# Doubling the pass-2 word buffers from four to eight slots, with the extra slots in ring_z and the pass-2 loops regrouped by eight

A Trainium2 kernel in raw Bass, reviewed for correctness before it was run.

## The reference

~~~python
import numpy as np
import jax
import jax.numpy as jnp
def _softmax(x, axis=-1):
    return jax.nn.softmax(x, axis=axis)
def _gelu(x):
    return jax.nn.gelu(x, approximate=True)
def _silu(x):
    return jax.nn.silu(x)
def _sigmoid(x):
    return jax.nn.sigmoid(x)
def _layernorm(x, axis=-1, eps=1e-5):
    m = jnp.mean(x, axis=axis, keepdims=True)
    v = jnp.var(x, axis=axis, keepdims=True)
    return (x - m) / jnp.sqrt(v + eps)
def _scatter_add(tgt, idx, src, axis=0):
    return tgt.at[idx].add(src)
def _segment_sum(src, seg, n):
    return jax.ops.segment_sum(src, seg, n)
kernel_name = 'mk_conv_preact_d2_conv_nchw512_25efb1'
def setup_inputs(seed: int = 0):
    np.random.seed(seed)
    _w = jnp.asarray
    def _rec_inputs():
        import jax
        import jax.numpy as jnp
        _gk = jax.random.key(seed)
        x = -0.0001546 + 1 * jax.random.normal(jax.random.fold_in(_gk, 1), (2048, 512, 8, 8), jnp.float32)
        return x
    x = _rec_inputs()
    def _L0_conv_setup():
        import jax, jax.numpy as jnp
        import numpy as np
        _TERMS = [(0, 0, 0, 1), (0, 1, 1, 1), (0, 2, 2, 1), (0, 3, 3, 1), (0, 4, 4, -1), (0, 5, 5, -1), (0, 6, 6, -1), (0, 7, 7, -1), (1, 0, 1, 1), (1, 1, 0, 1), (1, 2, 4, -1), (1, 3, 5, 1), (1, 4, 2, 1), (1, 5, 3, -1), (1, 6, 7, -1), (1, 7, 6, -1), (2, 0, 2, 1), (2, 1, 4, 1), (2, 2, 0, 1), (2, 3, 6, -1), (2, 4, 1, -1), (2, 5, 7, 1), (2, 6, 3, 1), (2, 7, 5, -1), (3, 0, 3, 1), (3, 1, 5, -1), (3, 2, 6, 1), (3, 3, 0, 1), (3, 4, 7, -1), (3, 5, 1, -1), (3, 6, 2, -1), (3, 7, 4, 1), (4, 0, 4, 1), (4, 1, 2, 1), (4, 2, 1, -1), (4, 3, 7, 1), (4, 4, 0, 1), (4, 5, 6, -1), (4, 6, 5, 1), (4, 7, 3, -1), (5, 0, 5, 1), (5, 1, 3, -1), (5, 2, 7, 1), (5, 3, 1, 1), (5, 4, 6, 1), (5, 5, 0, 1), (5, 6, 4, -1), (5, 7, 2, -1), (6, 0, 6, 1), (6, 1, 7, -1), (6, 2, 3, -1), (6, 3, 2, 1), (6, 4, 5, -1), (6, 5, 4, 1), (6, 6, 0, 1), (6, 7, 1, 1), (7, 0, 7, 1), (7, 1, 6, 1), (7, 2, 5, -1), (7, 3, 4, 1), (7, 4, 3, 1), (7, 5, 2, -1), (7, 6, 1, 1), (7, 7, 0, 1)]
        def _clifford_table():
            T = np.zeros((8, 8, 8), dtype=np.float32)
            for k, p, q, s in _TERMS:
                T[k, p, q] = s
            return jnp.asarray(T)
        _T = _clifford_table()
        key = jax.random.key(seed)
        k1, k2 = jax.random.split(key)
        C_in, C_out = (8, 8)
        x = jax.random.normal(k1, (4096, 512, C_in, 8), dtype=jnp.float32)
        weight = jax.random.normal(k2, (C_out, C_in, 8), dtype=jnp.float32) * C_in ** (-0.5)
        bias = jnp.zeros((C_out, 8), dtype=jnp.float32)
        return {'x': x, 'weight': weight, 'bias': bias}
    _L0_conv_all = _L0_conv_setup()
    _L0_conv_in = {k: v for k, v in _L0_conv_all.items() if k in ('weight', 'bias', )}
    del _L0_conv_all
    def _L1_conv_setup():
        import jax, jax.numpy as jnp
        import numpy as np
        from jax import lax
        EPS = 1e-05
        GROUPS = 16
        def _batchnorm(x, gamma, beta):
            m = jnp.mean(x, axis=(0, 2, 3), keepdims=True)
            v = jnp.mean((x - m) ** 2, axis=(0, 2, 3), keepdims=True)
            xhat = (x - m) * lax.rsqrt(v + EPS)
            return xhat * gamma[None, :, None, None] + beta[None, :, None, None]
        @jax.custom_vjp
        def binary_act(x):
            return jnp.sign(x)
        def _ba_fwd(x):
            return (jnp.sign(x), x)
        def _ba_bwd(x, g):
            return (jnp.clip(2.0 - 2.0 * jnp.abs(x), a_min=0.0) * g,)
        binary_act.defvjp(_ba_fwd, _ba_bwd)
        @jax.custom_vjp
        def binary_weight(w):
            return jnp.sign(w)
        def _bw_fwd(w):
            return (jnp.sign(w), w)
        def _bw_bwd(w, g):
            mask = jnp.logical_or(w >= 1.0, w <= -1.0)
            return (jnp.where(mask, 0.0, g),)
        binary_weight.defvjp(_bw_fwd, _bw_bwd)
        def _weight_scale(w):
            co = w.shape[0]
            wf = w.reshape(co, -1)
            bw = wf - jnp.mean(wf, axis=-1, keepdims=True)
            std = jnp.std(wf - jnp.mean(wf, axis=-1, keepdims=True), axis=-1, ddof=1, keepdims=True)
            bw = bw / std
            sw = jnp.mean(jnp.abs(bw), axis=-1).reshape(co, 1, 1, 1)
            return lax.stop_gradient(sw)
        key = jax.random.key(seed)
        ks = jax.random.split(key, 7)
        N, C, H, W = (64, 512, 32, 32)
        k = 3
        x = jax.random.normal(ks[0], (N, C, H, W), dtype=jnp.float32)
        conv_w = jax.random.normal(ks[1], (C, C // GROUPS, k, k), dtype=jnp.float32) * 0.1
        bn1_gamma = jnp.ones((C,), jnp.float32)
        bn1_beta = jnp.zeros((C,), jnp.float32)
        bn2_gamma = jnp.ones((C,), jnp.float32)
        bn2_beta = jnp.zeros((C,), jnp.float32)
        prelu_a = jnp.full((C,), 0.25, jnp.float32)
        return {'x': x, 'conv_w': conv_w, 'bn1_gamma': bn1_gamma, 'bn1_beta': bn1_beta, 'bn2_gamma': bn2_gamma, 'bn2_beta': bn2_beta, 'prelu_a': prelu_a}
    _L1_conv_all = _L1_conv_setup()
    _L1_conv_in = {k: v for k, v in _L1_conv_all.items() if k in ('conv_w', 'bn1_gamma', 'bn1_beta', 'bn2_gamma', 'bn2_beta', 'prelu_a', )}
    del _L1_conv_all
    return {
        "x": x,
        "L0_conv_weight": _L0_conv_in["weight"],
        "L0_conv_bias": _L0_conv_in["bias"],
        "L1_conv_conv_w": _L1_conv_in["conv_w"],
        "L1_conv_bn1_gamma": _L1_conv_in["bn1_gamma"],
        "L1_conv_bn1_beta": _L1_conv_in["bn1_beta"],
        "L1_conv_bn2_gamma": _L1_conv_in["bn2_gamma"],
        "L1_conv_bn2_beta": _L1_conv_in["bn2_beta"],
        "L1_conv_prelu_a": _L1_conv_in["prelu_a"],
    }
def reference(x, L0_conv_weight, L0_conv_bias, L1_conv_conv_w, L1_conv_bn1_gamma, L1_conv_bn1_beta, L1_conv_bn2_gamma, L1_conv_bn2_beta, L1_conv_prelu_a):
    import jax
    import jax.numpy as jnp
    def _L0_conv_ref(x, weight, bias):
        import jax, jax.numpy as jnp
        import numpy as np
        _TERMS = [(0, 0, 0, 1), (0, 1, 1, 1), (0, 2, 2, 1), (0, 3, 3, 1), (0, 4, 4, -1), (0, 5, 5, -1), (0, 6, 6, -1), (0, 7, 7, -1), (1, 0, 1, 1), (1, 1, 0, 1), (1, 2, 4, -1), (1, 3, 5, 1), (1, 4, 2, 1), (1, 5, 3, -1), (1, 6, 7, -1), (1, 7, 6, -1), (2, 0, 2, 1), (2, 1, 4, 1), (2, 2, 0, 1), (2, 3, 6, -1), (2, 4, 1, -1), (2, 5, 7, 1), (2, 6, 3, 1), (2, 7, 5, -1), (3, 0, 3, 1), (3, 1, 5, -1), (3, 2, 6, 1), (3, 3, 0, 1), (3, 4, 7, -1), (3, 5, 1, -1), (3, 6, 2, -1), (3, 7, 4, 1), (4, 0, 4, 1), (4, 1, 2, 1), (4, 2, 1, -1), (4, 3, 7, 1), (4, 4, 0, 1), (4, 5, 6, -1), (4, 6, 5, 1), (4, 7, 3, -1), (5, 0, 5, 1), (5, 1, 3, -1), (5, 2, 7, 1), (5, 3, 1, 1), (5, 4, 6, 1), (5, 5, 0, 1), (5, 6, 4, -1), (5, 7, 2, -1), (6, 0, 6, 1), (6, 1, 7, -1), (6, 2, 3, -1), (6, 3, 2, 1), (6, 4, 5, -1), (6, 5, 4, 1), (6, 6, 0, 1), (6, 7, 1, 1), (7, 0, 7, 1), (7, 1, 6, 1), (7, 2, 5, -1), (7, 3, 4, 1), (7, 4, 3, 1), (7, 5, 2, -1), (7, 6, 1, 1), (7, 7, 0, 1)]
        def _clifford_table():
            T = np.zeros((8, 8, 8), dtype=np.float32)
            for k, p, q, s in _TERMS:
                T[k, p, q] = s
            return jnp.asarray(T)
        _T = _clifford_table()
        wT = jnp.einsum('kpq,oip->oikq', _T.astype(weight.dtype), weight)
        out = jnp.einsum('oikq,biq->bok', wT, x.reshape(-1, *x.shape[-2:]))
        out = out.reshape(*x.shape[:-2], *out.shape[-2:])
        return out + bias
    def _L1_conv_ref(x, conv_w, bn1_gamma, bn1_beta, bn2_gamma, bn2_beta, prelu_a):
        import jax, jax.numpy as jnp
        import numpy as np
        from jax import lax
        EPS = 1e-05
        GROUPS = 16
        def _batchnorm(x, gamma, beta):
            m = jnp.mean(x, axis=(0, 2, 3), keepdims=True)
            v = jnp.mean((x - m) ** 2, axis=(0, 2, 3), keepdims=True)
            xhat = (x - m) * lax.rsqrt(v + EPS)
            return xhat * gamma[None, :, None, None] + beta[None, :, None, None]
        @jax.custom_vjp
        def binary_act(x):
            return jnp.sign(x)
        def _ba_fwd(x):
            return (jnp.sign(x), x)
        def _ba_bwd(x, g):
            return (jnp.clip(2.0 - 2.0 * jnp.abs(x), a_min=0.0) * g,)
        binary_act.defvjp(_ba_fwd, _ba_bwd)
        @jax.custom_vjp
        def binary_weight(w):
            return jnp.sign(w)
        def _bw_fwd(w):
            return (jnp.sign(w), w)
        def _bw_bwd(w, g):
            mask = jnp.logical_or(w >= 1.0, w <= -1.0)
            return (jnp.where(mask, 0.0, g),)
        binary_weight.defvjp(_bw_fwd, _bw_bwd)
        def _weight_scale(w):
            co = w.shape[0]
            wf = w.reshape(co, -1)
            bw = wf - jnp.mean(wf, axis=-1, keepdims=True)
            std = jnp.std(wf - jnp.mean(wf, axis=-1, keepdims=True), axis=-1, ddof=1, keepdims=True)
            bw = bw / std
            sw = jnp.mean(jnp.abs(bw), axis=-1).reshape(co, 1, 1, 1)
            return lax.stop_gradient(sw)
        res = x
        h = _batchnorm(x, bn1_gamma, bn1_beta)
        h = binary_act(h)
        sw = _weight_scale(conv_w)
        bw = binary_weight(conv_w) * sw
        h = lax.conv_general_dilated(h, bw, window_strides=(1, 1), padding=((1, 1), (1, 1)), feature_group_count=GROUPS, dimension_numbers=('NCHW', 'OIHW', 'NCHW'))
        h = _batchnorm(h, bn2_gamma, bn2_beta)
        h = h + res
        a = prelu_a[None, :, None, None]
        return jnp.where(h > 0, h, a * h)
    def _gn(v, G=32, eps=1e-5):
        B_, C_, H_, W_ = v.shape
        g = v.reshape(B_, G, C_ // G, H_, W_)
        m = jnp.mean(g, axis=(2, 3, 4), keepdims=True)
        s = jnp.var(g, axis=(2, 3, 4), keepdims=True)
        return ((g - m) / jnp.sqrt(s + eps)).reshape(v.shape)
    def _ln_c(v, eps=1e-6):
        m = jnp.mean(v, axis=1, keepdims=True)
        s = jnp.var(v, axis=1, keepdims=True)
        return (v - m) / jnp.sqrt(s + eps)
    def _ln_t(v, eps=1e-5):
        m = jnp.mean(v, axis=-1, keepdims=True)
        s = jnp.var(v, axis=-1, keepdims=True)
        return (v - m) / jnp.sqrt(s + eps)
    def _to_tokens(v):
        B_, C_, H_, W_ = v.shape
        return v.reshape(B_, C_, H_ * W_).transpose(0, 2, 1)
    def _from_tokens(t, like):
        B_, C_, H_, W_ = like.shape
        return t.transpose(0, 2, 1).reshape(B_, C_, H_, W_)
    x = x + _L0_conv_ref(_gn(x), L0_conv_weight, L0_conv_bias)
    x = x + _L1_conv_ref(_gn(x), L1_conv_conv_w, L1_conv_bn1_gamma, L1_conv_bn1_beta, L1_conv_bn2_gamma, L1_conv_bn2_beta, L1_conv_prelu_a)
    return x
_drawn_inputs = setup_inputs
def setup_inputs(seed=0):
    import zlib
    import numpy as np
    out = dict(_drawn_inputs(seed))
    spreads = {'L0_conv_bias': (0.0, 0.1),
     'L1_conv_bn1_gamma': (1.0, 0.598),
     'L1_conv_bn1_beta': (0.0, 0.1),
     'L1_conv_bn2_gamma': (1.0, 0.2),
     'L1_conv_bn2_beta': (0.0, 0.407),
     'L1_conv_prelu_a': (0.25, 0.6)}
    factors = {}
    for name, (base, spread) in spreads.items():
        noise = np.random.default_rng([zlib.crc32(name.encode()), seed]).standard_normal(out[name].shape)
        drawn = base * np.exp(spread * noise) if base else spread * noise
        out[name] = jnp.asarray(drawn.astype(out[name].dtype))
    for name, factor in factors.items():
        out[name] = (out[name] * factor).astype(out[name].dtype)
    return out
~~~

## The kernel before

This version passed the check below.

Parts that the change does not touch are left out, as marked.

~~~python
from contextlib import ExitStack
import numpy as np
import concourse.bass as bass
from concourse import mybir
ALU = mybir.AluOpType
ACT = mybir.ActivationFunctionType
F32 = mybir.dt.float32
F16 = mybir.dt.float16
BF16 = mybir.dt.bfloat16
I32 = mybir.dt.int32
U16 = mybir.dt.uint16
P = 128
C = 512
S = 64
SIDE = 8
J = C // P
NQ = 4
GC = 16
GROUPS = C // GC
SL = GC * S
FU = NQ * SL
UNIT = NQ * (P // GROUPS)
BANK = 512
PAIRS = GC // 2
HEAD = TAIL = 4
SLOTS = 4
EPS = 1e-5
ST = 6
TAPS = 9
CG = 32
IMG = 16
PACK = 1024.0
WORD = 64.0
OFFSET = float(CG * TAPS)
ROOT = 32.0
BATCH = 4
ON_DVE = 7
RANKS = 6 * 2 * NQ
SIGNS = ['++++----', '+++--+--', '+-+++--+', '+--++-+-', '+-+-++-+', '++---+++', '+++-+-+-', '++-++-++']
def clifford_terms():
    bits = [0, 1, 2, 4, 3, 5, 6, 7]
    table = np.zeros((8, 8, 8), np.float32)
    for k in range(8):
        for q in range(8):
            table[k, bits.index(bits[k] ^ bits[q]), q] = 1.0 if SIGNS[k][q] == "+" else -1.0
    return table
def two_layer_kernel(nc, x, w0, b0, conv_w, g1, be1, g2, be2, prelu_a, ident_in, quarter_in, clif_in, pick_in, route_in, out):
    N = x.shape[0]
    B = N // UNIT
    T2 = (B // 2) * J
    T3 = B
    assert B * UNIT == N and B % (2 * BATCH) == 0 and B > HEAD + TAIL
    xb = x.rearrange("(u n m) (g c) h w -> u (m g) n (c h w)", n=NQ, m=4, g=GROUPS)
    ob = out.rearrange("(u n m) (g c) h w -> u (m g) n (c h w)", n=NQ, m=4, g=GROUPS)
    y_dram = nc.dram_tensor("y_scratch", [B // 4, 4 * P * FU], F32).ap()
    h_dram = nc.dram_tensor("h_scratch", [B // 4, 2 * P * FU], I32).ap()
    y_unit = y_dram.rearrange("b (p c u f) -> b u p c f", p=P, c=GC, u=4)
    y_half = y_dram.rearrange("b (p a c d f) -> b a d p c f", p=P, a=2, c=GC // 2, d=2)
    h_half = h_dram.rearrange("b (p a c d f) -> b a d p c f", p=P, a=2, c=GC // 2, d=2)
    y_chan = y_dram.rearrange("b (v m k c d f) -> (b v) k d c m f", v=2, m=2, k=J, c=P, d=2)
    h_chan = h_dram.rearrange("b (v m k c f) -> (b v) k c m f", v=2, m=2, k=J, c=P)
    with ExitStack() as ctx:
        def sb(name, shape, dt=F32):
            return ctx.enter_context(nc.sbuf_tensor(name, shape, dt))
        def sem(name):
            return ctx.enter_context(nc.semaphore(name))
        ring_x = sb("ring_x", [P, SLOTS, FU])
        ring_z = sb("ring_z", [P, 2, FU])
        ring_y = sb("ring_y", [P, 2, FU])
        ring_g = sb("ring_g", [P, SLOTS, SL])
# ... lines 71 to 137 left out
        z_tup = early[:, 1024:1792].rearrange("p (s n c t) -> p s n c t", s=SLOTS, n=NQ, c=GC)
        late_16 = late[:, :, :].rearrange("p s f -> p (s f)").bitcast(F16)
        conv_wT = late_16[:, 0:J * TAPS * P].rearrange("p (k t f) -> p k t f", k=J, t=TAPS)
        frame = late_16[:, J * TAPS * P:J * TAPS * P + 2 * IMG * S].rearrange("p (k f) -> p k f", k=2)
        prep_y = ring_y[:, :, :].rearrange("p s f -> p (s f)")
        cw = prep_y[:, 0:J * CG * TAPS].rearrange("p (k f) -> p k f", k=J)
        cw_cent = prep_y[:, 2048:2048 + J * CG * TAPS].rearrange("p (k f) -> p k f", k=J)
        cw_sign = prep_y[:, 4096:4096 + J * TAPS * P // 2].bitcast(BF16).rearrange("p (k t f) -> p k t f", k=J, t=TAPS)
        clif = prep_y[0:S, 6912:6912 + 8 * P].rearrange("p (k f) -> p k f", k=8)
        psT = ctx.enter_context(nc.psum_tensor("psT", [P, 2, SL], F32))
        psV = ctx.enter_context(nc.psum_tensor("psV", [P, 2, SL], F32))
        h_acc = [psT[:, 0, :], psT[:, 1, :], psV[:, 0, :], psV[:, 1, :]]
        def y2_slot(s):
            return ring_x[:, s // 2, 2048 * (s % 2):2048 * (s % 2) + 2048]
        def word_slot(s):
            return ring_x[:, 2, 1024 * s:1024 * s + 1024].bitcast(I32)
        def sign_slot(s):
            return ring_x[:, 3, 1024 * s:1024 * s + 1024].bitcast(F16)
        def sign_half(s, e):
            return sign_slot(s).rearrange("p (r e f) -> p e r f", e=2, f=NQ * SIDE)[:, e]
        def y3_slot(s):
            return (ring_y if s < 2 else ring_z)[:, s % 2, :].rearrange("p (c e f) -> p e c f", e=2, c=8)
        def h3_slot(s):
            ring = ring_g if s < 2 else ring_gT
            return ring[:, 2 * (s % 2):2 * (s % 2) + 2, :].rearrange("p s f -> p (s f)").bitcast(I32)
        def t_slot(s):
            return ring_x[:, s, :].rearrange("p (c f) -> p c f", c=8)
        def relu_slot(m):
            return late[:, m // 4, BANK * (m % 4):BANK * (m % 4 + 1)]
        def sum_bank(m):
            return h_acc[m // 2][:, BANK * (m % 2):BANK * (m % 2 + 1)]
        def o_slot(s):
            return ring_x[:, 2 + s, :].rearrange("p (e n f) -> p e n f", e=2, n=NQ)
        def by_channel(tile, m):
            return tile.rearrange("p e n f -> p (e n) f")[:, :, S * m:S * (m + 1)]
        const_loaded = sem("const_loaded")
        cleared = sem("cleared")
# ... lines 175 to 206 left out
        pivoted = sem("pivoted")
        bn1_step = sem("bn1_step")
        bn1_mean = sem("bn1_mean")
        bn1_var = sem("bn1_var")
        bn1_pow = sem("bn1_pow")
        bn1_ready = sem("bn1_ready")
        bn1_routed = sem("bn1_routed")
        y2_loaded = [sem(f"y2_loaded{s}") for s in range(SLOTS)]
        signed = sem("signed")
        packed = sem("packed")
        conv_done = sem("conv_done")
        unpacked = sem("unpacked")
        h_counted = sem("h_counted")
        h_agged = sem("h_agged")
        h_kept = sem("h_kept")
        h_stored = [sem(f"h_stored{s}") for s in range(SLOTS)]
        bn2_step = sem("bn2_step")
        bn2_pow = sem("bn2_pow")
        bn2_ready = sem("bn2_ready")
        bn2_masked = sem("bn2_masked")
        bn2_routed = sem("bn2_routed")
        y3_loaded = [sem(f"y3_loaded{s}") for s in range(SLOTS)]
        h3_loaded = [sem(f"h3_loaded{s}") for s in range(SLOTS)]
        bn2_scaled = sem("bn2_scaled")
        gn_copied = sem("gn_copied")
        affine_done = sem("affine_done")
        relu_done = sem("relu_done")
        x1_rebuilt = sem("x1_rebuilt")
        combined = sem("combined")
        diag_done = sem("diag_done")
        fused = sem("fused")
        added = sem("added")
        out_stored = [sem(f"out_stored{s}") for s in range(2)]
        def rounds(eng, body, total, head=HEAD):
            loops = (total - head - TAIL) // SLOTS
            for c in range(head):
                body(0, c)
            with eng.Fori(0, loops) as i:
                for c in range(head, head + SLOTS):
                    body(i, c)
            for c in range(head, head + TAIL):
                body(loops, c)
        def from_round(i, c, n):
            return not (isinstance(i, int) and SLOTS * i + c < n)
        def until(i, c, n):
            return not (isinstance(i, int) and SLOTS * i + c >= n)
        def row(ap, b):
            if isinstance(b, int):
                return ap[b]
            one = ap[bass.ds(b, 1)]
            return one.rearrange("a p f -> (a p) f") if len(one.shape) == 3 else one.rearrange(
                "a p n f -> (a p) n f")
        N_CONST = 16
        SCALES = 8
        CELLS = 8
        BN2_VE = 18
        block = ctx.enter_context(nc.Block())
        @block.sync
        def _(sp):
            def load_x(i, c):
                s = c % SLOTS
                sp.dma_start(ring_x[:, s, :].rearrange("p (n f) -> p n f", n=NQ), row(xb, SLOTS * i + c)).then_inc(
                    x_loaded[s], 16)
            load_x(0, 0)
            for dst, src in ((ident[:, :], ident_in), (quarter[:, :], quarter_in), (clif, clif_in),
# ... lines 272 to 277 left out
                             (w0_sb[:, :], w0.rearrange("o i p -> (i p) o"))):
                sp.dma_start(dst, src, allow_slow_non_contiguous=True).then_inc(const_loaded, 16)
            sp.wait_ge(cleared, 1)
            sp.dma_start(brow[0:1, :], b0.rearrange("(a o) k -> a (o k)", a=1)).then_inc(const_loaded, 16)
            load_x(0, 1)
            for m in range(4):
                sp.dma_start(slope[GROUPS * m:GROUPS * (m + 1), :],
                             prelu_a.rearrange("(q j) -> q j", j=GC)).then_inc(const_loaded, 16)
            load_x(0, 2)
            def store_y(i, c):
                b = SLOTS * i + c
                sp.wait_ge(y_done, 4 * b + 4)
                sp.dma_start(row(y_unit[:, c % SLOTS], i + c // SLOTS), ring_y[:, c % 2, :].rearrange("p (c f) -> p c f", c=GC)).then_inc(
                    y_stored[c % 2], 16)
            def pass1(i, c):
                b = SLOTS * i + c
                if until(i, c, B - 3):
                    if from_round(i, c, 1):
                        sp.wait_ge(evicted, 4 * b)
                    load_x(i, c + 3)
                if from_round(i, c, 2):
                    store_y(i, c - 2)
            rounds(sp, pass1, B)
            def load_y2(i, c):
                s = c % SLOTS
                for d in range(2):
                    sp.dma_start(y2_slot(s).rearrange("p (m d f) -> p m d f", m=2, d=2)[:, :, d],
                                 row(y_chan[:, c % J, d], i + c // J)).then_inc(y2_loaded[s], 16)
            sp.wait_ge(evicted, 4 * (B - 2))
            sp.wait_ge(y_stored[0], 32)
            sp.wait_ge(y_stored[1], 32)
            for c in range(SLOTS):
                load_y2(0, c)
            loops1 = (B - SLOTS) // SLOTS
            store_y(loops1, SLOTS - 2)
            sp.wait_ge(y_last, NQ)
            sp.dma_start(y_unit[B // 4 - 1, SLOTS - 1], ring_y[:, 1, :].rearrange("p (c f) -> p c f", c=GC)).then_inc(y_stored[1], 16)
            for s in range(2):
                sp.wait_ge(y_stored[s], 16 * (B // 2))
            def store_h(i, c):
                t = SLOTS * i + c
                sp.wait_ge(unpacked, t + 1)
                sp.dma_start(row(h_chan[:, c % J], i + c // J),
                             word_slot(c % SLOTS).rearrange("p (m f) -> p m f", m=2)).then_inc(h_stored[c % SLOTS], 16)
            def pass2(i, c):
                t = SLOTS * i + c
                if until(i, c, T2 - SLOTS):
                    sp.wait_ge(signed, t + 1)
                    load_y2(i, c + SLOTS)
                if from_round(i, c, 3):
                    store_h(i, c - 3)
            rounds(sp, pass2, T2, 2 * HEAD)
            def load_3(i, c):
                s = c % SLOTS
                sp.dma_start(y3_slot(s).rearrange("p e c f -> p c e f"),
                             row(y_half[:, c % 2, c // 2 % 2], i + c // SLOTS).rearrange("p c (e f) -> p c e f", e=2)).then_inc(
                                 y3_loaded[s], 16)
                sp.dma_start(h3_slot(s).rearrange("p (c f) -> p c f", c=8),
                             row(h_half[:, c % 2, c // 2 % 2], i + c // SLOTS)).then_inc(h3_loaded[s], 16)
            for s in range(SLOTS):
                sp.wait_ge(h_stored[s], 32)
            loops2 = (T2 - SLOTS) // SLOTS
            for c in range(1, SLOTS):
                store_h(loops2, c)
                load_3(0, c - 1)
            load_3(0, SLOTS - 1)
            for s in range(SLOTS):
                sp.wait_ge(h_stored[s], 16 * (T2 // SLOTS))
            def store_out(i, c):
                half = c % 2
                for e in range(2):
                    sp.dma_start(row(ob, SLOTS * i + c // 2 * 2 + e)[:, :, 512 * half:512 * half + 512],
                                 o_slot(half)[:, e]).then_inc(out_stored[half], 16)
            def pass3(i, c):
                t = SLOTS * i + c
                if from_round(i, c, 1):
                    sp.wait_ge(added, 8 * t)
                    if until(i, c, T3 - 3):
                        load_3(i, c + 3)
                    store_out(i, c - 1)
            rounds(sp, pass3, T3)
            sp.wait_ge(added, 8 * T3)
            store_out((T3 - SLOTS) // SLOTS, SLOTS - 1)
            for s in range(2):
                sp.wait_ge(out_stored[s], 16 * T3)
        @block.gpsimd
        def _(pool):
# ... lines 365 to 389 left out
            def normalise_z(i, c, j):
                b, s = SLOTS * i + c, c % SLOTS
                if j == 0:
                    pool.wait_ge(u_small, b + 1)
                    if from_round(i, c, 2):
                        pool.wait_ge(y_stored[c % 2], 16 * (2 * i + c // 2))
                    pool.sem_inc(y_begun)
                pool.tensor_scalar(
                    ring_y[:, c % 2, :].rearrange("p (r n s) -> p n r s", r=GC, n=NQ)[:, j],
                    ring_z[:, c % 2, SL * j:SL * (j + 1)].rearrange("p (r s) -> p r s", r=GC),
                    u_r[:, s, j:j + 1], u_nm[:, s, j:j + 1], ALU.mult, ALU.add).then_inc(y_done, 1)
            def u_scale(i, c):
                b, s = SLOTS * i + c, c % SLOTS
                kept = gn[:, b, :, :] if isinstance(b, int) else gn[:, bass.ds(b, 1), :, :].rearrange(
                    "p a m n -> p (a m) n")
                pool.wait_ge(z_agged, 4 * b + 4)
# ... lines 406 to 415 left out
            def wide(ap):
                return ap.unsqueeze(2).to_broadcast([P, NQ, GC])
            def cells(i, c):
                b, s = SLOTS * i + c, c % SLOTS
# ... lines 420 to 428 left out
                pool.wait_ge(cell, done + 3)
                if isinstance(b, int) and b == 0:
                    pool.tensor_copy(pivot[:, :], cell_u[:, 0, :]).then_inc(pivoted, 1)
                    pool.wait_ge(pivoted, 1)
# ... lines 433 to 441 left out
            def pass1(i, c):
                if until(i, c, B - 1):
                    x_scale(i, c + 1)
                if from_round(i, c, 2):
                    cells(i, c - 2)
                if from_round(i, c, 1):
                    u_scale(i, c - 1)
                    for j in range(NQ):
                        normalise_z(i, c - 1, j)
            rounds(pool, pass1, B)
            last = (B - SLOTS) // SLOTS
            cells(last, SLOTS - 2)
# ... lines 454 to 463 left out
        def _(act):
# ... lines 465 to 474 left out
            def copy_turned(i, c, n):
                step = 4 * (SLOTS * i + c) + n
                act.wait_ge(turned, step + 1)
                if from_round(i, c, 1) or n >= SLOTS:
                    act.wait_ge(mixed, step - 3)
                act.activation(ring_gT[:, n % SLOTS, :], psT[:, n % 2, :], ACT.Copy).then_inc(gT_done, 1)
            def x_mean(i, c, j):
                s = c % SLOTS
                if j == 0:
                    act.wait_ge(x_loaded[s], 16 * (i + c // SLOTS + 1))
                act.activation(ring_g[:, 2 * (j % 2), :], ring_x[:, s, SL * j:SL * (j + 1)], ACT.Copy,
                               scale=-1.0 / (SL * ROOT), accum_out=x_ms[:, s, 0, j:j + 1]).then_inc(x_meaned, 1)
            def x_square(i, c, j):
                s = c % SLOTS
                act.wait_ge(x_meaned, 4 * (SLOTS * i + c) + j + 1)
                act.activation(ring_g[:, 2 * (j % 2) + 1, :], ring_x[:, s, SL * j:SL * (j + 1)], ACT.Square,
                               bias=x_ms[:, s, 0, j:j + 1], scale=1.0 / ROOT,
                               accum_out=x_var[:, s, j:j + 1]).then_inc(x_squared, 1)
# ... lines 493 to 506 left out
            def pass1(i, c):
                for j in range(NQ):
                    ahead = until(i, c, B - 2)
                    if ahead:
                        x_mean(i, c + 2, j)
                    if j == 3 and until(i, c, B - 1):
                        copy_rank(i, c + 1)
                    if j > 0 and ahead:
                        x_square(i, c + 2, j - 1)
                    elif j == 0 and until(i, c, B - 1):
                        x_square(i, c + 1, NQ - 1)
                    if j < 2 or until(i, c, B - 1):
                        copy_turned(i, c, j + 2)
            rounds(act, pass1, B)
            act.wait_ge(u_small, B)
            act.wait_ge(y_stored[1], 16 * (B // 2 - 1))
            for j in range(NQ):
                act.activation(ring_y[:, 1, :].rearrange("p (r n s) -> p n r s", r=GC, n=NQ)[:, j],
                               ring_z[:, 1, SL * j:SL * (j + 1)].rearrange("p (r s) -> p r s", r=GC), ACT.Identity,
                               bias=u_nm[:, SLOTS - 1, j:j + 1], scale=u_r[:, SLOTS - 1, j:j + 1]).then_inc(y_last, 1)
            def take_sign(i, c):
                t, s = SLOTS * i + c, c % SLOTS
                act.wait_ge(y2_loaded[s], 32 * (i + c // SLOTS + 1))
                if from_round(i, c, 2):
                    act.wait_ge(packed, t - 1)
                act.activation(sign_slot(c % 2).rearrange("p (a n b) -> p n a b", a=SIDE, n=2 * IMG),
                               y2_slot(s).rearrange("p (n a b) -> p n a b", n=2 * IMG, a=SIDE),
                               ACT.Sign, bias=bn1_c[:, c % J, 1:2], scale=bn1_c[:, c % J, 0:1]).then_inc(signed, 1)
            def unpack(i, c):
                t, s = SLOTS * i + c, c % SLOTS
                act.wait_ge(conv_done, t + 1)
                if from_round(i, c, SLOTS):
                    act.wait_ge(h_stored[s], 16 * (i + c // SLOTS))
                    act.wait_ge(h_counted, t - 3)
                act.activation(word_slot(s).rearrange("p (n a b) -> p a n b", n=IMG, a=SIDE),
                               h_acc[s].rearrange("p (a n b) -> p a n b", n=IMG, a=SIDE),
                               ACT.Copy, bias=OFFSET * WORD * (PACK + 1.0), scale=WORD).then_inc(unpacked, 1)
            act.wait_ge(bn1_ready, 1)
            def pass2(i, c):
                take_sign(i, c)
                if from_round(i, c, 2):
                    unpack(i, c - 2)
            rounds(act, pass2, T2, 2 * HEAD)
            last = (T2 - SLOTS) // SLOTS
            unpack(last, SLOTS - 2)
            unpack(last, SLOTS - 1)
            def relu(i, c):
                t = SLOTS * i + c
                for m in range(8):
                    ch = 8 * (c % 2) + m
                    if from_round(i, c, 1):
                        if m == ON_DVE:
                            act.wait_ge(fused, t)
                        else:
                            act.wait_ge(combined, 8 * t + m - 7)
                    act.activation(relu_slot(m), t_slot(c % 2)[:, m], ACT.Relu, bias=minus_b2[:, ch:ch + 1],
                                   scale=-1.0).then_inc(relu_done, 1)
            def rebuild_x1(i, c):
                t, s = SLOTS * i + c, c % SLOTS
                act.wait_ge(gn_copied, t + 1)
                act.wait_ge(affine_done, t + 1)
# ... lines 568 to 574 left out
            def pass3(i, c):
                rebuild_x1(i, c)
                relu(i, c)
            rounds(act, pass3, T3)
        @block.vector
        def _(dve):
# ... lines 581 to 637 left out
            def evict(i, c, j):
                b, s = SLOTS * i + c, c % SLOTS
                dve.wait_ge(mixed, 4 * b + j + 1)
                if from_round(i, c, 2):
                    dve.wait_ge(y_done, 4 * b + j - 7)
                cols = slice(SL * j, SL * (j + 1))
                dve.scalar_tensor_tensor(out=ring_z[:, c % 2, cols], in0=psV[:, j % 2, :], scalar=x_r[:, s, j:j + 1],
                                         in1=ring_x[:, s, cols], op0=ALU.mult, op1=ALU.add).then_inc(evicted, 1)
            def z_stat(i, c, j):
                s = c % SLOTS
                if j == 0 and from_round(i, c, SLOTS):
                    dve.wait_ge(cell, CELLS * (SLOTS * i + c - 3))
                dve.wait_ge(evicted, 4 * (SLOTS * i + c) + j + 1)
                for r in range(PAIRS):
                    last = dve.bn_stats(z_tup[:, s, j, 2 * r:2 * r + 2, :].rearrange("p h t -> p (h t)"),
                                        ring_z[:, c % 2, SL * j + 2 * S * r:SL * j + 2 * S * (r + 1)].rearrange(
                                            "p (h s) -> p s h", h=2))
                last.then_inc(z_counted, 1)
# ... lines 656 to 658 left out
            def slice_before(i, c, j, n):
                return (i, c, j - n) if j >= n else (i, c - 1, j - n + NQ)
            def pass1(i, c):
                b = SLOTS * i + c
                for j in range(NQ):
                    counted = j > 1 or from_round(i, c, 1)
                    if counted:
                        dve.wait_ge(z_counted, 4 * b + j - 1)
                    evict(i, c, j)
                    if counted:
                        z_aggregate(*slice_before(i, c, j, 2))
                    if j > 0 or from_round(i, c, 1):
                        z_stat(*slice_before(i, c, j, 1))
            rounds(dve, pass1, B)
            last = (B - SLOTS) // SLOTS
            z_stat(last, SLOTS - 1, NQ - 1)
# ... lines 675 to 707 left out
            dve.wait_ge(bn1_pow, 1)
            step(dve.tensor_tensor(bn1_c[:, :, 0], gb1[:, 0, :], bt[:, 9, 0:J], ALU.mult), bn1_step, done)
            step(dve.tensor_tensor(bt[:, 11, 0:J], psV[:, 0, 0:J], bn1_c[:, :, 0], ALU.mult), bn1_step, done)
            dve.tensor_tensor(bn1_c[:, :, 1], gb1[:, 1, :], bt[:, 11, 0:J], ALU.subtract).then_inc(bn1_ready, 1)
            WIDE = SLOTS * BATCH
            def pack(i, c):
                t = WIDE * i + c
                dve.wait_ge(signed, t + 1)
                if not (isinstance(i, int) and t < 2):
                    dve.wait_ge(conv_done, t - 1)
                dve.scalar_tensor_tensor(out=frame[:, c % 2, :].rearrange("p (r f) -> p r f", f=NQ * SIDE),
                                         in0=sign_half(c % 2, 1), scalar=PACK, in1=sign_half(c % 2, 0),
                                         op0=ALU.mult, op1=ALU.add).then_inc(packed, 1)
            def h_stat(i, c):
                dve.wait_ge(unpacked, WIDE * i + c + 1)
                parts = word_slot(c % SLOTS).bitcast(U16)
                for q in range(4):
                    last = dve.bn_stats(h_tup[:, c % J, c // J, q, :], parts[:, BANK * q:BANK * (q + 1)])
                last.then_inc(h_counted, 1)
            def h_aggregate(k):
                tuples = h_tup[:, k, :, :, :].rearrange("p a q t -> p (a q) t")
                for e in range(2):
                    last = dve.bn_aggr(h_agg[:, k, e, :], tuples[:, :, 3 * e:3 * e + 3])
                last.then_inc(h_agged, 1)
            def h_keep(batch):
                to = h_mv[:, batch] if isinstance(batch, int) else h_mv[:, bass.ds(batch, 1)].rearrange("p a k e m -> p (a k) e m")
                dve.wait_ge(h_agged, J * batch + J)
                dve.tensor_scalar(to, h_agg[:, :, :, :], 1.0, None, ALU.mult).then_inc(h_kept, 1)
            def pass2(i, c, begun=True):
                t = WIDE * i + c
                lag = begun or c >= 3
                if begun and c == 3:
                    dve.wait_ge(h_counted, t - 3)
                if begun and c == 5:
                    dve.wait_ge(h_kept, i)
                pack(i, c)
                if begun and c == 3:
                    for k in range(J):
                        h_aggregate(k)
                if begun and c == 3:
                    dve.wait_ge(h_agged, J * i)
                if lag and c >= 3:
                    h_stat(i, c - 3)
                elif lag:
                    h_stat(i - 1, c - 3 + WIDE)
                if begun and c == 4:
                    h_keep(i - 1)
            loops = T2 // WIDE
            for c in range(WIDE):
                pass2(0, c, False)
            with dve.Fori(1, loops) as i:
                for c in range(WIDE):
                    pass2(i, c)
            for c in range(WIDE - 3, WIDE):
                h_stat(loops - 1, c)
            dve.wait_ge(h_counted, T2)
            for k in range(J):
                h_aggregate(k)
            h_keep(loops - 1)
            done = [0]
            n2 = B // 2 // BATCH
# ... lines 769 to 799 left out
            step(dve.tensor_tensor(hb[:, 5, :, 1], hb[:, 5, :, 0], bn2_c[:, :, 0], ALU.mult), bn2_step, done)
            dve.tensor_tensor(bn2_c[:, :, 1], gb2[:, 1, :], hb[:, 5, :, 1], ALU.subtract).then_inc(bn2_ready, 1)
            own = route[:, 12:20].unsqueeze(1).to_broadcast([P, J, 8])
            for n in range(2):
                dve.wait_ge(bn2_ready, n + 1)
                for m in range(4):
                    last = dve.tensor_tensor(bn2_m[:, n, 32 * m:32 * m + 32].rearrange("p (k a) -> p k a", k=J),
                                             bn2_c[:, :, n].unsqueeze(2).to_broadcast([P, J, 8]), own, ALU.mult)
                last.then_inc(bn2_masked, 1)
            dve.wait_ge(bn2_routed, 2)
            dve.tensor_scalar(minus_b2[:, :], psT[:, 1, 0:GC], -1.0, None, ALU.mult).then_inc(bn2_scaled, 1)
            dve.tensor_scalar(scale_l[:, :], psT[:, 0, 0:GC], 1.0 / WORD, None, ALU.mult).then_inc(bn2_scaled, 1)
            dve.tensor_scalar(bn2_q[:, :, :].rearrange("p j s -> p s j"), psT[:, :, 0:GC], 1.0, None, ALU.mult).then_inc(
                bn2_scaled, 1)
            dve.wait_ge(bn2_scaled, 3)
            for s in range(SLOTS):
                dve.wait_ge(h_stored[s], 16 * (T2 // SLOTS))
            def copy_gn(i, c):
                t = SLOTS * i + c
                unit = 2 * (2 * i + c // 2)
                stats = gn[:, unit:unit + 2, :, :] if isinstance(unit, int) else gn[:, bass.ds(unit, 2), :, :]
                if from_round(i, c, SLOTS):
                    dve.wait_ge(x1_rebuilt, t - 3)
                dve.tensor_scalar(gnb[:, c % SLOTS, :, :, :], stats, 1.0, None, ALU.mult).then_inc(gn_copied, 1)
            def affine(i, c):
                t, s = SLOTS * i + c, c % SLOTS
                dve.wait_ge(y3_loaded[s], 16 * (i + c // SLOTS + 1))
                dve.wait_ge(h3_loaded[s], 16 * (i + c // SLOTS + 1))
                if from_round(i, c, 2):
                    dve.wait_ge(added, 8 * t - 8)
                parts = h3_slot(s).bitcast(U16).rearrange("p (c f e) -> p e c f", c=8, e=2)
                for m in range(8):
                    ch = 8 * (c % 2) + m
                    for e in range(2):
                        scale = scale_l[:, ch:ch + 1] if e == 0 else bn2_q[:, ch, 0:1]
                        last = dve.scalar_tensor_tensor(out=t_slot(c % 2)[:, m, 256 * e:256 * (e + 1)], in0=parts[:, e, m, :],
                                                        scalar=scale, in1=y3_slot(s)[:, e, m, :], op0=ALU.mult, op1=ALU.add)
                last.then_inc(affine_done, 1)
            def finish(i, c):
# ... lines 839 to 841 left out
                dve.scalar_tensor_tensor(out=t_slot(c % 2)[:, ON_DVE], in0=relu_slot(ON_DVE), scalar=one_less[:, own:own + 1],
                                         in1=t_slot(c % 2)[:, ON_DVE], op0=ALU.mult, op1=ALU.add).then_inc(fused, 1)
                if from_round(i, c, 2):
                    dve.wait_ge(out_stored[c % 2], 32 * (2 * i + c // 2))
                for m in range(8):
# ... lines 847 to 854 left out
            def pass3(i, c):
                copy_gn(i, c)
                affine(i, c)
                if from_round(i, c, 1):
                    finish(i, c - 1)
            rounds(dve, pass3, T3)
            last = (T3 - SLOTS) // SLOTS
            finish(last, SLOTS - 1)
        @block.tensor
        def _(pe):
            def turn(i, c, j):
                s = c % SLOTS
                step = 4 * (SLOTS * i + c) + j
                if j == 0:
                    pe.wait_ge(x_loaded[s], 16 * (i + c // SLOTS + 1))
                if from_round(i, c, 1) or j >= 2:
                    pe.wait_ge(gT_done, step - 1)
                for r in range(PAIRS):
                    last = pe.transpose(psT[:, j % 2, P * r:P * (r + 1)],
                                        ring_x[:, s, SL * j + P * r:SL * j + P * (r + 1)], ident[:, :])
                last.then_inc(turned, 1)
            def turn_rank(i, c):
# ... lines 877 to 879 left out
            def product(i, c, j):
                step = 4 * (SLOTS * i + c) + j
                if from_round(i, c, 1) or j >= 2:
                    pe.wait_ge(evicted, step - 1)
                for h in range(2):
# ... lines 885 to 911 left out
            def pass1(i, c):
                b = SLOTS * i + c
                for j in range(NQ):
                    more = j < 2 or until(i, c, B - 1)
                    pe.wait_ge(gT_done, 4 * b + j + 1)
                    if j == 3 and more:
                        turn_rank(i, c + 1)
                    product(i, c, j)
                    if j == 3 and more:
                        pe.wait_ge(rank_done, b + 2)
                    if more:
                        turn(i, c + j // 2, (j + 2) % NQ)
            rounds(pe, pass1, B)
            pe.wait_ge(bn1_step, 11)
            pe.matmul(psT[:, 0, 0:GC], quarter[:, :], bt[:, 3, :], start=True, stop=True).then_inc(bn1_mean, 1)
# ... lines 927 to 933 left out
            def inside(first, count, shift):
                return range(max(first, -shift), min(first + count, SIDE - shift))
            def pass2(i, c):
                t, s = SLOTS * i + c, c % SLOTS
                pe.wait_ge(packed, t + 1)
                if from_round(i, c, SLOTS):
                    pe.wait_ge(unpacked, t - 3)
                rows = frame[:, c % 2, :].rearrange("p (r b) -> p r b", b=SIDE)
                sums = h_acc[s].rearrange("p (r b) -> p r b", b=SIDE)
                for h in range(2):
                    for tap in taps:
                        dy, dx = tap // 3 - 1, tap % 3 - 1
                        a, b = inside(4 * h, 4, dy), inside(0, SIDE, dx)
                        last = pe.matmul(sums[:, IMG * a.start:IMG * a.stop, b.start:b.stop], conv_wT[:, c % J, tap, :],
                                         rows[:, IMG * (a.start + dy):IMG * (a.stop + dy), b.start + dx:b.stop + dx],
                                         start=(tap == taps[0]), stop=(tap == taps[-1]))
                last.then_inc(conv_done, 1)
            rounds(pe, pass2, T2, 2 * HEAD)
            for n in range(2):
                pe.wait_ge(bn2_masked, n + 1)
                pe.matmul(psT[:, n, 0:GC], bn2_m[:, n, :], route[:, 20:36], start=True, stop=True).then_inc(bn2_routed, 1)
            pe.wait_ge(diag_done, 1)
            def pass3(i, c):
                t, s = SLOTS * i + c, c % SLOTS
                pe.wait_ge(x1_rebuilt, t + 1)
                for m in range(8):
                    if from_round(i, c, 1):
                        pe.wait_ge(added, 8 * t + m - 7)
                    if m == ON_DVE:
# ... lines 963 to 968 left out
                    pe.matmul(sum_bank(m), diag[:, 8 * (c % 2) + m, :], relu_slot(m),
                              start=False, stop=True).then_inc(combined, 1)
            rounds(pe, pass3, T3)
_NAMES = ["x", "L0_conv_weight", "L0_conv_bias", "L1_conv_conv_w", "L1_conv_bn1_gamma", "L1_conv_bn1_beta",
          "L1_conv_bn2_gamma", "L1_conv_bn2_beta", "L1_conv_prelu_a"]
# ... lines 974 to 992 left out
def kernel(**inputs):
# ... lines 994 to 998 left out
    args = [nc.dram_tensor(n, a.shape, mybir.dt.from_np(a.dtype), kind="ExternalInput").ap()
            for n, a in arrays.items()]
    out = nc.dram_tensor("out", inputs["x"].shape, F32, kind="ExternalOutput").ap()
# ... lines 1002 to 1005 left out
~~~

## The change

Pass 2 unpacks each convolution result into an integer word slot, which is stored to DRAM by DMA and counted by the Vector engine with `bn_stats`. The change gives that hand-off eight slots instead of four, so the Scalar engine waits for a store and a count eight steps old rather than four. The four new slots reuse the half of `ring_z` that is idle in pass 2, `ring_z[:, 1, :]`. The Sync and Scalar loops advance eight steps per trip so that slot and semaphore indices stay static, and the last pass-3 preload is moved behind the final store waits.

~~~diff
--- before.py
+++ after.py
@@ -23,8 +23,9 @@
 BANK = 512
 PAIRS = GC // 2
 HEAD = TAIL = 4
 SLOTS = 4
+WORDS = 8
 EPS = 1e-5
 ST = 6
 TAPS = 9
 CG = 32
@@ -149,9 +150,10 @@
         h_acc = [psT[:, 0, :], psT[:, 1, :], psV[:, 0, :], psV[:, 1, :]]
         def y2_slot(s):
             return ring_x[:, s // 2, 2048 * (s % 2):2048 * (s % 2) + 2048]
         def word_slot(s):
-            return ring_x[:, 2, 1024 * s:1024 * s + 1024].bitcast(I32)
+            ring, r = (ring_x[:, 2, :], s) if s < 4 else (ring_z[:, 1, :], s - 4)
+            return ring[:, 1024 * r:1024 * r + 1024].bitcast(I32)
         def sign_slot(s):
             return ring_x[:, 3, 1024 * s:1024 * s + 1024].bitcast(F16)
         def sign_half(s, e):
             return sign_slot(s).rearrange("p (r e f) -> p e r f", e=2, f=NQ * SIDE)[:, e]
@@ -218,9 +220,9 @@
         unpacked = sem("unpacked")
         h_counted = sem("h_counted")
         h_agged = sem("h_agged")
         h_kept = sem("h_kept")
-        h_stored = [sem(f"h_stored{s}") for s in range(SLOTS)]
+        h_stored = [sem(f"h_stored{s}") for s in range(WORDS)]
         bn2_step = sem("bn2_step")
         bn2_pow = sem("bn2_pow")
         bn2_ready = sem("bn2_ready")
         bn2_masked = sem("bn2_masked")
@@ -236,21 +238,21 @@
         diag_done = sem("diag_done")
         fused = sem("fused")
         added = sem("added")
         out_stored = [sem(f"out_stored{s}") for s in range(2)]
-        def rounds(eng, body, total, head=HEAD):
-            loops = (total - head - TAIL) // SLOTS
+        def rounds(eng, body, total, head=HEAD, size=SLOTS):
+            loops = (total - head - size) // size
             for c in range(head):
                 body(0, c)
             with eng.Fori(0, loops) as i:
-                for c in range(head, head + SLOTS):
+                for c in range(head, head + size):
                     body(i, c)
-            for c in range(head, head + TAIL):
+            for c in range(head, head + size):
                 body(loops, c)
-        def from_round(i, c, n):
-            return not (isinstance(i, int) and SLOTS * i + c < n)
-        def until(i, c, n):
-            return not (isinstance(i, int) and SLOTS * i + c >= n)
+        def from_round(i, c, n, size=SLOTS):
+            return not (isinstance(i, int) and size * i + c < n)
+        def until(i, c, n, size=SLOTS):
+            return not (isinstance(i, int) and size * i + c >= n)
         def row(ap, b):
             if isinstance(b, int):
                 return ap[b]
             one = ap[bass.ds(b, 1)]
@@ -301,9 +303,9 @@
             def load_y2(i, c):
                 s = c % SLOTS
                 for d in range(2):
                     sp.dma_start(y2_slot(s).rearrange("p (m d f) -> p m d f", m=2, d=2)[:, :, d],
-                                 row(y_chan[:, c % J, d], i + c // J)).then_inc(y2_loaded[s], 16)
+                                 row(y_chan[:, c % J, d], 2 * i + c // J)).then_inc(y2_loaded[s], 16)
             sp.wait_ge(evicted, 4 * (B - 2))
             sp.wait_ge(y_stored[0], 32)
             sp.wait_ge(y_stored[1], 32)
             for c in range(SLOTS):
@@ -314,36 +316,36 @@
             sp.dma_start(y_unit[B // 4 - 1, SLOTS - 1], ring_y[:, 1, :].rearrange("p (c f) -> p c f", c=GC)).then_inc(y_stored[1], 16)
             for s in range(2):
                 sp.wait_ge(y_stored[s], 16 * (B // 2))
             def store_h(i, c):
-                t = SLOTS * i + c
+                t = WORDS * i + c
                 sp.wait_ge(unpacked, t + 1)
-                sp.dma_start(row(h_chan[:, c % J], i + c // J),
-                             word_slot(c % SLOTS).rearrange("p (m f) -> p m f", m=2)).then_inc(h_stored[c % SLOTS], 16)
+                sp.dma_start(row(h_chan[:, c % J], 2 * i + c // J),
+                             word_slot(c % WORDS).rearrange("p (m f) -> p m f", m=2)).then_inc(h_stored[c % WORDS], 16)
             def pass2(i, c):
-                t = SLOTS * i + c
-                if until(i, c, T2 - SLOTS):
+                t = WORDS * i + c
+                if until(i, c, T2 - SLOTS, WORDS):
                     sp.wait_ge(signed, t + 1)
                     load_y2(i, c + SLOTS)
-                if from_round(i, c, 3):
+                if from_round(i, c, 3, WORDS):
                     store_h(i, c - 3)
-            rounds(sp, pass2, T2, 2 * HEAD)
+            rounds(sp, pass2, T2, WORDS, WORDS)
             def load_3(i, c):
                 s = c % SLOTS
                 sp.dma_start(y3_slot(s).rearrange("p e c f -> p c e f"),
                              row(y_half[:, c % 2, c // 2 % 2], i + c // SLOTS).rearrange("p c (e f) -> p c e f", e=2)).then_inc(
                                  y3_loaded[s], 16)
                 sp.dma_start(h3_slot(s).rearrange("p (c f) -> p c f", c=8),
                              row(h_half[:, c % 2, c // 2 % 2], i + c // SLOTS)).then_inc(h3_loaded[s], 16)
-            for s in range(SLOTS):
-                sp.wait_ge(h_stored[s], 32)
-            loops2 = (T2 - SLOTS) // SLOTS
-            for c in range(1, SLOTS):
+            for s in range(WORDS):
+                sp.wait_ge(h_stored[s], 16)
+            loops2 = (T2 - WORDS) // WORDS
+            for c in range(WORDS - 3, WORDS):
                 store_h(loops2, c)
-                load_3(0, c - 1)
+                load_3(0, c - (WORDS - 3))
+            for s in range(WORDS):
+                sp.wait_ge(h_stored[s], 16 * (T2 // WORDS))
             load_3(0, SLOTS - 1)
-            for s in range(SLOTS):
-                sp.wait_ge(h_stored[s], 16 * (T2 // SLOTS))
             def store_out(i, c):
                 half = c % 2
                 for e in range(2):
                     sp.dma_start(row(ob, SLOTS * i + c // 2 * 2 + e)[:, :, 512 * half:512 * half + 512],
@@ -524,33 +526,33 @@
                 act.activation(ring_y[:, 1, :].rearrange("p (r n s) -> p n r s", r=GC, n=NQ)[:, j],
                                ring_z[:, 1, SL * j:SL * (j + 1)].rearrange("p (r s) -> p r s", r=GC), ACT.Identity,
                                bias=u_nm[:, SLOTS - 1, j:j + 1], scale=u_r[:, SLOTS - 1, j:j + 1]).then_inc(y_last, 1)
             def take_sign(i, c):
-                t, s = SLOTS * i + c, c % SLOTS
-                act.wait_ge(y2_loaded[s], 32 * (i + c // SLOTS + 1))
-                if from_round(i, c, 2):
+                t, s = WORDS * i + c, c % SLOTS
+                act.wait_ge(y2_loaded[s], 32 * (2 * i + c // SLOTS + 1))
+                if from_round(i, c, 2, WORDS):
                     act.wait_ge(packed, t - 1)
                 act.activation(sign_slot(c % 2).rearrange("p (a n b) -> p n a b", a=SIDE, n=2 * IMG),
                                y2_slot(s).rearrange("p (n a b) -> p n a b", n=2 * IMG, a=SIDE),
                                ACT.Sign, bias=bn1_c[:, c % J, 1:2], scale=bn1_c[:, c % J, 0:1]).then_inc(signed, 1)
             def unpack(i, c):
-                t, s = SLOTS * i + c, c % SLOTS
+                t, s = WORDS * i + c, c % SLOTS
                 act.wait_ge(conv_done, t + 1)
-                if from_round(i, c, SLOTS):
-                    act.wait_ge(h_stored[s], 16 * (i + c // SLOTS))
-                    act.wait_ge(h_counted, t - 3)
-                act.activation(word_slot(s).rearrange("p (n a b) -> p a n b", n=IMG, a=SIDE),
+                if from_round(i, c, WORDS, WORDS):
+                    act.wait_ge(h_stored[c % WORDS], 16 * (i + c // WORDS))
+                    act.wait_ge(h_counted, t - 7)
+                act.activation(word_slot(c % WORDS).rearrange("p (n a b) -> p a n b", n=IMG, a=SIDE),
                                h_acc[s].rearrange("p (a n b) -> p a n b", n=IMG, a=SIDE),
                                ACT.Copy, bias=OFFSET * WORD * (PACK + 1.0), scale=WORD).then_inc(unpacked, 1)
             act.wait_ge(bn1_ready, 1)
             def pass2(i, c):
                 take_sign(i, c)
-                if from_round(i, c, 2):
+                if from_round(i, c, 2, WORDS):
                     unpack(i, c - 2)
-            rounds(act, pass2, T2, 2 * HEAD)
-            last = (T2 - SLOTS) // SLOTS
-            unpack(last, SLOTS - 2)
-            unpack(last, SLOTS - 1)
+            rounds(act, pass2, T2, 2 * WORDS, WORDS)
+            last = (T2 - WORDS) // WORDS
+            unpack(last, WORDS - 2)
+            unpack(last, WORDS - 1)
             def relu(i, c):
                 t = SLOTS * i + c
                 for m in range(8):
                     ch = 8 * (c % 2) + m
@@ -719,9 +721,9 @@
                                          in0=sign_half(c % 2, 1), scalar=PACK, in1=sign_half(c % 2, 0),
                                          op0=ALU.mult, op1=ALU.add).then_inc(packed, 1)
             def h_stat(i, c):
                 dve.wait_ge(unpacked, WIDE * i + c + 1)
-                parts = word_slot(c % SLOTS).bitcast(U16)
+                parts = word_slot(c % WORDS).bitcast(U16)
                 for q in range(4):
                     last = dve.bn_stats(h_tup[:, c % J, c // J, q, :], parts[:, BANK * q:BANK * (q + 1)])
                 last.then_inc(h_counted, 1)
             def h_aggregate(k):
@@ -811,10 +813,10 @@
             dve.tensor_scalar(scale_l[:, :], psT[:, 0, 0:GC], 1.0 / WORD, None, ALU.mult).then_inc(bn2_scaled, 1)
             dve.tensor_scalar(bn2_q[:, :, :].rearrange("p j s -> p s j"), psT[:, :, 0:GC], 1.0, None, ALU.mult).then_inc(
                 bn2_scaled, 1)
             dve.wait_ge(bn2_scaled, 3)
-            for s in range(SLOTS):
-                dve.wait_ge(h_stored[s], 16 * (T2 // SLOTS))
+            for s in range(WORDS):
+                dve.wait_ge(h_stored[s], 16 * (T2 // WORDS))
             def copy_gn(i, c):
                 t = SLOTS * i + c
                 unit = 2 * (2 * i + c // 2)
                 stats = gn[:, unit:unit + 2, :, :] if isinstance(unit, int) else gn[:, bass.ds(unit, 2), :, :]
~~~

## The check

The check is the build for the chip, then a run in the instruction-level simulator with its race detector on. The run must end, and the outputs must be finite and agree with the reference within bounds. The ways it can end:

A. it passes
B. a data race: two accesses to the same memory (SBUF, PSUM or DRAM) that nothing orders, a PSUM bank conflict among them
C. a semaphore race: a wait that different increments can meet, or an increment or clear that is not ordered with a wait and can change what the wait sees
D. deadlock or hang: instructions wait on each other for ever, whether the build finds the cycle, the simulator stops, or the run times out
E. NaN or inf turns up in an output or on the way
F. wrong values: finite, but they differ from the reference by more than the check allows
G. a read of memory that was never written or still holds another tile's data, or an access out of bounds
H. the build refuses the kernel: no space, an operand or instruction that the hardware rules do not allow, or a check of the builder such as low-precision accumulation
I. the chip stops the program with an error

## The review, before the run

Sizes: B = 2048/16 = 128, T2 = 64·4 = 256, T3 = 128.

**Loop coverage, safe.**
- Sync uses head 8 and size 8: 30 trips cover t = 8..247, and the tail covers 248..255.
- Scalar uses head 16: 29 trips cover 16..247, and the tail covers 248..255.
- Tensor keeps size 4 with 61 trips and a tail of 252..255. Pass 1 and pass 3 keep their counts, since TAIL equals SLOTS.

**Indices, safe.**
- `2 * i + c // J` equals t//4 and ends at row 63 of 64.
- `load_y2` stops at t + 4 = 255. The trailing `store_h(31, 5..7)` covers t = 253..255.
- On the Vector engine, `c % WORDS` with WIDE = 16 equals t mod 8, including the `c-3+WIDE` branch.

**Semaphore counts, safe.**
- `y2_loaded` is waited at 32·(t//4 + 1), with two DMAs per use.
- `unpack` waits for `16 * (i + c // WORDS)`, the stores already made from that slot, and for `h_counted` at t-7, which covers `h_stat(t-8)`.
- Each `h_stored` semaphore has one store in flight, because the next unpack of the slot waits for it. The totals are 32·16 = 512, as the final waits ask.
- The early wait for 16 on all eight covers t = 0..7, which is exactly row 0 of `h_dram`, the row that `load_3(0, 0..3)` reads.

**Progress, safe.** Unpack t needs the store of t-8, which Sync issues at step t-5, and a count that lags by three. No cycle appears.

**Space and shape.** `ring_z[:, 1, :]` holds 4096 floats, which is four slots of 1024. Only four semaphores are added. No PSUM bank changes hands differently.

**Entering pass 2, safe.** The new slots are first written by `unpack(0, 4)`.
- The Scalar engine's final read of `ring_z[:, 1]` increments `y_last`. Sync waits on it before issuing the y2 load for t = 4, and the sign for t = 4 waits on that load.
- The Vector statistics on that half precede `bn1_ready`, which Scalar waits on.
- Aliases in omitted lines cannot be checked.

**Leaving pass 2, the least trusted place.** `y3_slot(3)` is `ring_z[:, 1, :]`, the same bytes as word slots 4..7. `load_3(0, SLOTS - 1)` therefore overwrites the words of t = 252..255 by DMA. These words have two readers: the store DMA and the Vector engine's `h_stat`.

The new code waits only for the first reader, with `sp.wait_ge(h_stored[s], 16 * (T2 // WORDS))`. Nothing in the Sync stream waits on `h_counted`.

Indirect paths do not close the gap.
- `store_h` for t = 255 waits on `unpacked` 256. `unpack` of 255 waits on `h_counted` ≥ 248, which covers counts only through t = 247.
- It also waits on `conv_done` 256, hence on `packed` 256. In Vector program order `pack` of 255 follows `h_stat` of 251 and precedes `h_stat` of 252.
- So the counts of 252, 253, 254 and 255, exactly the four in `ring_z[:, 1]`, have no edge to the load.

`dve.wait_ge(h_counted, T2)` is on the Vector engine and does not hold Sync.

In the old version all word slots lay in `ring_x[:, 2]`, which the Vector engine itself reuses as `o_slot` in pass 3, after its own waits. No load DMA reused those bytes then, so the missing edge is new.

In time the load may land late, because three larger preloads are queued ahead of it. The values may well be right, but the Trainium skill's DMA page names completion semaphores as the ordering an author has. A detector that asks for an ordering edge will report the `bn_stats` read against the y3 load. A `sp.wait_ge(h_counted, T2)` before that load would close it.

**Numerics.** The arithmetic is unchanged.

Chances: A 14%, B 76%, C 3%, D 2%, E 1%, F 2%, G 1%, H 1%, I 0%.

Forecast: B.

## The result

The version failed with a data race.

~~~text
RaceCondition: Single-core race (core 0)
WRITE(ring_z) without proper synchronization with prior op READ(ring_z) which is DVE instruction #6588, but this WRITE is only synchronized with DVE instructions through #6587. The current op is SDMA packets on HWDGE queue of SP (qSPDynamicHW) engines 0,1,2,3,4,5,6,7,8,9,10,11,12,13,14,15 (#1046 on engine 0).
Prior Instruction I-3779 : DVE BNStats wait:S[unpacked]>=R[DVE_tmp_3743] out=[dt.float32@h_tup_set+72:[[384, 128], [1, 6]]] in=[dt.uint16@ring_z_set+8192:[[16384, 128], [1, 512]]] 
Current Instruction I-478 :  SP DMACopy wait:S[h_stored7]>=512 out=[dt.float32@ring_z_set+4096:[[8192, 128], [512, 8], [1, 512]]] in=[dt.float32@y_scratch_set+8704:[[16384, 128], [1024, 8], [1, 512]]] queue=qSPDynamicHW mode=Copy oob_is_err=True cce_op=AluOpType.bypass single_packet=False ant_dge_precooked=True  update:S[y3_loaded3]+=16
~~~

## The repair

A later version passed the same check. Against the failing version:

~~~diff
--- before.py
+++ after.py
@@ -338,18 +338,19 @@
                              row(h_half[:, c % 2, c // 2 % 2], i + c // SLOTS)).then_inc(h3_loaded[s], 16)
             for s in range(WORDS):
                 sp.wait_ge(h_stored[s], 16)
             loops2 = (T2 - WORDS) // WORDS
             for c in range(WORDS - 3, WORDS):
                 store_h(loops2, c)
                 load_3(0, c - (WORDS - 3))
             for s in range(WORDS):
                 sp.wait_ge(h_stored[s], 16 * (T2 // WORDS))
+            sp.wait_ge(h_counted, T2)
             load_3(0, SLOTS - 1)
             def store_out(i, c):
                 half = c % 2
                 for e in range(2):
                     sp.dma_start(row(ob, SLOTS * i + c // 2 * 2 + e)[:, :, 512 * half:512 * half + 512],
                                  o_slot(half)[:, e]).then_inc(out_stored[half], 16)
             def pass3(i, c):
                 t = SLOTS * i + c
                 if from_round(i, c, 1):
~~~

## Why

The fault is a missing order between the Vector engine's last counts and one DMA load at the start of pass 3.

The change places word slots 4 to 7 in the second half of `ring_z`: `ring, r = (ring_x[:, 2, :], s) if s < 4 else (ring_z[:, 1, :], s - 4)`. For s = 3, `y3_slot(s)` returns `ring_z[:, s % 2, :]`, which is the same 4096 floats. `load_3(0, SLOTS - 1)` therefore overwrites word slots 4 to 7. At the end of pass 2 these hold the words of t = 252 to 255.

Those words have two readers. One is the store DMA, and `sp.wait_ge(h_stored[s], 16 * (T2 // WORDS))` waits for it. The other is `h_stat`, which runs `bn_stats` on the Vector engine and increments `h_counted`. The failing Sync stream never waits on `h_counted`.

The message fits this exactly.
- The writer waits for `h_stored7` ≥ 512, which is 16·32. It writes `ring_z_set+4096`, the start of `ring_z[:, 1]`, and updates `y3_loaded3`. It is the y part of `load_3(0, 3)`.
- The reader starts at uint16 element 8192, which is byte 16384, the same address.
- Its output is `h_tup_set+72`. Each `c // J` step is 4·6 = 24 elements and each `c % J` step is 96 (a row holds 384), so 72 means c // J = 3, c % J = 0 and q = 0. Hence c = 12 in the trip of sixteen, which is word slot 4.

The trip follows from the indirect edges.
- The load waits on the store of t = 255, which waits on `unpacked` 256.
- `unpack` of t = 255 waits on `h_counted` ≥ 248, which covers counts only through t = 247.
- It also waits on `conv_done` 256, and that convolution needs `packed` 256.
- On the Vector engine, `pack` of t = 255 comes directly before `h_stat` of t = 252. Everything up to that pack is ordered before the load, and nothing after it is.

The first unordered read is thus the q = 0 `bn_stats` of t = 252, with i = 15 and c = 12. "Through #6587" then falls on that pack. The absolute numbers cannot be recounted, because lines are left out. The counts of 253, 254 and 255 are unordered in the same way.

In the old version all word slots lay in `ring_x[:, 2]`, and no load of pass 3 writes there. The change moved `load_3(0, SLOTS - 1)` behind the store waits, which closes the hazard for one reader only.

The repair is the single line `sp.wait_ge(h_counted, T2)` before that load. `h_stat` increments `h_counted` once per call, on the last of its four `bn_stats`, in Vector program order. A value of 256 therefore means every `bn_stats` read of every word slot has completed.

This is a real ordering edge on the missing reader, so it cures the fault rather than silencing the check. It adds no cycle: the last counts' own wait is on `unpacked`, and neither it nor the Vector work before them depends on the held load. The later version passed with it.

The lines on loop sizes, `2 * i + c // J`, the eight `h_stored` semaphores and `unpack`'s wait at t - 7 stand unchanged in the passing version and are not the fault. The other three preloads write `ring_y`, `ring_z[:, 0]`, `ring_g` and `ring_gT`, which hold no word slot.

The evidence does not settle whether the load would actually have overtaken the counts. The failing version's output values are not shown.

## On a chip

It could do harm: if the load landed before the last `bn_stats` reads, y values read as uint16 words would enter the second batch norm's statistics, and wrong output would follow with nothing in the kernel to report it. This rests on the code and on the Trainium skill's "Trainium Architecture — The Big Picture", which says that the engines run in parallel and synchronise only through semaphores. Whether the timing on a chip would ever let the load win is not shown (not run).

## The review in hindsight

The review named the fault, the place and the letter. The deciding step was to list the readers of the overwritten bytes and test each for an edge: "The new code waits only for the first reader". It then followed the indirect chain and found that "the counts of 252, 253, 254 and 255" have no edge to the load. The tool's first offending read is the first of these four, and the fix it proposed is the repair.

One check is thinner than it reads. Under "Entering pass 2, safe" it lists the Scalar and Vector reads of `ring_z[:, 1]` but not the Pool engine's, although `normalise_z` reads `ring_z[:, c % 2, ...]`. That read is closed by code the review does not quote. `evict` waits `y_done` at `4 * b + j - 7`, which for b = 127 and j = 3 is 504 and covers Pool's last odd unit, 125. Unit 127 is normalised by the Scalar engine. The conclusion stands.

The remark that the load "may land late, because three larger preloads are queued ahead of it" does not say larger than what. All four preloads move the same amount; loads queued ahead may delay the last one, but they order nothing against the counts.

## What to carry to other kernels

When a buffer is moved into memory that a later phase reuses, list every reader of the old contents, DMA stores and compute engines alike, and find a wait for each in the stream that issues the overwriting load. A wait on the store's semaphore does not by itself order another engine's reads of the same bytes. Follow indirect edges with numbers at the end of the phase: the reuse wait of a ring of eight slots orders counts eight steps old, so the last trips need a further edge, such as a wait for the full total.
